# A change to a kernel

A Trainium2 kernel in raw Bass. Each change is traced through the code before it is run; then its result is given, and at the end why.

## The inputs

From the reference program:

~~~python
kernel_name = 'mk_prb_d1_jaxref_r8_b21353'
_drawn_inputs = setup_inputs
def setup_inputs(seed: int=0):
    np.random.seed(seed)
    _w = jnp.asarray
    def _L0_attn_setup():
        import jax, jax.numpy as jnp
        import numpy as np
        import math
        N_EMBED = 256
        N_HEAD = 16
        HEAD_DIM = N_EMBED // N_HEAD // 2
        LAYER = 2
        LAMBDA_INIT = 0.8 - 0.6 * math.exp(-0.3 * (LAYER - 1))
        B, T = (2, 256)
        EPS = 1e-05
        def _causal_sdpa(q, k, v):
            Tq = q.shape[2]
            scale = 1.0 / math.sqrt(q.shape[-1])
            scores = jnp.einsum('bhqd,bhkd->bhqk', q, k) * scale
            mask = jnp.tril(jnp.ones((Tq, Tq), dtype=bool))
            scores = jnp.where(mask, scores, -jnp.inf)
            probs = jax.nn.softmax(scores, axis=-1)
            return jnp.einsum('bhqk,bhkv->bhqv', probs, v)
        key = jax.random.key(seed)
        ks = jax.random.split(key, 7)
        s = 1.0 / math.sqrt(N_EMBED)
        return {'x': jax.random.normal(ks[0], (B, T, N_EMBED), dtype=jnp.float32), 'Wqkv': jax.random.normal(ks[1], (N_EMBED, 3 * N_EMBED), dtype=jnp.float32) * s, 'Wproj': jax.random.normal(ks[2], (N_EMBED, N_EMBED), dtype=jnp.float32) * s, 'lambda_q1': jax.random.normal(ks[3], (HEAD_DIM,), dtype=jnp.float32) * 0.1, 'lambda_k1': jax.random.normal(ks[4], (HEAD_DIM,), dtype=jnp.float32) * 0.1, 'lambda_q2': jax.random.normal(ks[5], (HEAD_DIM,), dtype=jnp.float32) * 0.1, 'lambda_k2': jax.random.normal(ks[6], (HEAD_DIM,), dtype=jnp.float32) * 0.1}
    _L0_attn_in = _L0_attn_setup()
    def _L0_ffn_setup():
        import jax, jax.numpy as jnp
        import numpy as np
        BF16 = jnp.bfloat16
        E4M3 = jnp.float8_e4m3fn
        FEATURES = 256
        HIDDEN = 1024
        B, S = (4, 256)
        def _qdot(x, w, out_dtype=BF16):
            return jnp.dot(x.astype(E4M3), w.astype(E4M3), preferred_element_type=out_dtype)
        key = jax.random.key(seed)
        k1, k2, k3 = jax.random.split(key, 3)
        x = jax.random.normal(k1, (B, S, FEATURES), dtype=BF16)
        w_gating = jax.random.normal(k2, (2, FEATURES, HIDDEN), dtype=jnp.float32) / np.sqrt(FEATURES)
        w_linear = jax.random.normal(k3, (HIDDEN, FEATURES), dtype=jnp.float32) / np.sqrt(HIDDEN)
        return {'x': x, 'w_gating': w_gating, 'w_linear': w_linear}
    _L0_ffn_in = _L0_ffn_setup()
    _d = {'L0_attn_x': _L0_attn_in['x'], 'L0_attn_Wqkv': _L0_attn_in['Wqkv'], 'L0_attn_Wproj': _L0_attn_in['Wproj'], 'L0_attn_lambda_q1': _L0_attn_in['lambda_q1'], 'L0_attn_lambda_k1': _L0_attn_in['lambda_k1'], 'L0_attn_lambda_q2': _L0_attn_in['lambda_q2'], 'L0_attn_lambda_k2': _L0_attn_in['lambda_k2'], 'L0_ffn_w_gating': _L0_ffn_in['w_gating'], 'L0_ffn_w_linear': _L0_ffn_in['w_linear']}
    _x0 = _d['L0_attn_x']
    _d['L0_attn_x'] = jax.random.normal(jax.random.fold_in(jax.random.key(seed), 1), (1, 1024, 256), dtype=_x0.dtype)
    del _x0
    return _d
def setup_inputs(seed=0):
    import zlib
    import numpy as np
    out = dict(_drawn_inputs(seed))
    spreads = {}
    factors = {'L0_attn_lambda_k1': 41.885, 'L0_attn_lambda_q2': 6.881, 'L0_attn_lambda_k2': 4.014}
    for name, (base, spread) in spreads.items():
        noise = np.random.default_rng([zlib.crc32(name.encode()), seed]).standard_normal(out[name].shape)
        drawn = base * np.exp(spread * noise) if base else spread * noise
        out[name] = jnp.asarray(drawn.astype(out[name].dtype))
    for name, factor in factors.items():
        out[name] = (out[name] * factor).astype(out[name].dtype)
    return out
~~~

## The kernel

This version passes the check below. Parts that the changes do not touch are left out, as marked.

~~~python
import math
from contextlib import ExitStack
import concourse.bass as bass
from concourse import mybir
ALU = mybir.AluOpType
ACT = mybir.ActivationFunctionType
AX_X = mybir.AxisListType.X
F32 = mybir.dt.float32
BF16 = mybir.dt.bfloat16
FP8 = mybir.dt.float8e4
I32 = mybir.dt.int32
F32R = mybir.dt.float32r
P = 128
T = 1024
C = 256
TB = T // P
KC = C // P
HEADS = 16
DK = 8
DV = 16
HG = 4
J = 4
BR = 2
GROUPS = HG * BR
HID = 1024
# ... lines 26 to 32 stand in the diff
SCALE = 1.0 / math.sqrt(DK)
# ... lines 34 to 79 stand in the diff
    def mark(self, ins):
        ins.then_inc(self.sem, 1)
        self.n += 1
    def wait(self):
        self.eng.wait_ge(self.sem, self.n)
    def step(self, ins):
# ... lines 86 to 93 stand in the diff
        def sem(name):
            return ctx.enter_context(nc.semaphore(name))
        ps = ctx.enter_context(nc.psum_tensor("ps", [P, 8, HALF], F32))
        probs = sb("probs", [P, KEPT * J, HALF], F32)
        arena = probs[:, :, :].rearrange("p s u -> p (s u)")
        taken = [0]
        def early(words):
            at = taken[0]
# ... lines 102 to 109 left out
        early(T)
        gated = early(T).bitcast(BF16).rearrange("p (r n) -> p r n", r=RING)
        y = arena[:, 4 * T:6 * T].rearrange("p (b c) -> p b c", b=TB)
# ... lines 113 to 118 stand in the diff
        x8 = area8[:, 8 * T:10 * T].rearrange("p (k t) -> p k t", k=KC)
# ... lines 120 to 127 stand in the diff
        xn_t = sb("xn_t", [P, KC, T], F32)
        fin = xn_t[:, :, :].rearrange("p k t -> p (k t)").rearrange("p (b g d) -> p b g d", b=32, g=HG)
        x_sb = sb("x_sb", [P, TB, C], F32)
        w_p = sb("w_p", [P, 2, C], F32)
        ffn = sb("ffn", [P, TB // 2, HALF], BF16)
        parts = sb("parts", [P, 4, 2, T], F32R)
        parts_f32 = parts[:, :, :, :].bitcast(F32)
        attn2 = parts_f32[:, 0, 0, 0:256].rearrange("p (b d) -> p b d", d=DV)
# ... lines 136 to 142 stand in the diff
        mean_var = sb("mean_var", [P, TB, 2], F32)
        rstd = sb("rstd", [P, 3, TB], F32)
        lam_in = sb("lam_in", [P, 4, DK], F32)
        lam_w = sb("lam_w", [P, 16], F32)
        lam_junk = sb("lam_junk", [P, 2, DK], F32)
# ... lines 148 to 160 stand in the diff
        m_dram = nc.dram_tensor("m_parts", [BR, HG * J, NPART, T], BF16, kind="Internal").ap()
        x_in = [sem(f"x_in{b}") for b in range(TB // 2)]
        wq_in, wg_in, wl_in, wp_in, lam_in_s = (sem(n) for n in (
            "wq_in", "wg_in", "wl_in", "wp_in", "lam_in_s"))
        ident_set, causal_set, v_ones, ones_set, picks_set = (sem(n) for n in (
            "ident_set", "causal_set", "v_ones", "ones_set", "picks_set"))
        dve_own, pool_own, dve_general0, dve_went_on = (sem(n) for n in (
            "dve_own", "pool_own", "dve_general0", "dve_went_on"))
# ... lines 169 to 176 stand in the diff
        squared, norms_ready, norms_taken = (sem(n) for n in ("squared", "norms_ready", "norms_taken"))
        round_ready, round_taken = sem("round_ready"), sem("round_taken")
        flag_ready, shift_ready = sem("flag_ready"), sem("shift_ready")
        st_in = [sem(f"stack{g}_in") for g in range(GROUPS)]
        full_ready, one_ready, row_scores, row_taken, max_ready, max_t, max_split, m_written = (
            [sem(f"{n}{br}") for br in range(BR)] for n in (
                "full_ready", "one_ready", "row_scores", "row_taken", "max_ready", "max_t", "max_split", "m_written"))
        m_in = [[sem(f"m_in{br}_{s}") for s in range(2)] for br in range(BR)]
        scores_ready, exp_done, masked = sem("scores_ready"), sem("exp_done"), sem("masked")
        o_ready, o_taken = sem("o_ready"), sem("o_taken")
        ms_ready, rms_ready, out_t_ready, y_ready, y_added, y_copied, y_out = (sem(n) for n in (
            "ms_ready", "rms_ready", "out_t_ready", "y_ready", "y_added", "y_copied", "y_out"))
# ... lines 189 to 196 stand in the diff
                for k in range(KC):
                    sp.dma_start(w_gate[:, g, k, :], w_gating[g, k * P:(k + 1) * P, :]).then_inc(wg_in, 16)
            for n, v in enumerate((lq1, lk1, lq2, lk2)):
                sp.dma_start(lam_in[:, n, :], v.partition_broadcast(P)).then_inc(lam_in_s, 16)
            sp.dma_start(w_lin, w_linear.rearrange("(c p) n -> p c n", p=P)).then_inc(wl_in, 16)
# ... lines 202 to 206 left out
            def stack(g):
                br, hg = g // HG, g % HG
                for c in range(4):
                    sp.dma_start(q_st[c:P:4, g % STACKS, :].bitcast(F32),
                                 parts_f32[32 * hg:32 * hg + 32, 2 * br, c % 2, :]).then_inc(st_in[g], 16)
                    sp.dma_start(k_st[c:P:4, g % STACKS, :].bitcast(F32),
                                 parts_f32[32 * hg:32 * hg + 32, 2 * br + 1, c // 2, :]).then_inc(st_in[g], 16)
            def maxima(g):
                br, hg = g // HG, g % HG
                for j in range(J):
# ... lines 217 to 223 stand in the diff
            for g in range(STACKS):
                stack(g)
            sp.wait_ge(flag_ready, 1)
            large1 = sp.value_load(flag[0:1, 0:1], min_val=0, max_val=1)
            with sp.If(large1 == 1):
                sp.wait_ge(max_split[0], 1)
                sp.dma_start(m_dram[0], max_parts).then_inc(m_written[0], 16)
# ... lines 231 to 237 stand in the diff
            with sp.If(large1 == 0):
                for i in range(HG):
                    second(i)
            sp.wait_ge(flag_ready, 2)
            large2 = sp.value_load(flag[0:1, 1:2], min_val=0, max_val=1)
            with sp.If(large2 == 1):
                sp.wait_ge(max_split[1], 1)
                sp.dma_start(m_dram[1], max_parts).then_inc(m_written[1], 16)
# ... lines 246 to 270 stand in the diff
                own.step(pool.memset(v, 1.0))
                own.step(pool.affine_select(out=v, in_=v, pattern=[[0, 4], [-J * DK, HG], [-DK, J]],
                                            compare_op=ALU.is_ge, fill=0.0, base=0, channel_multiplier=1))
                pool.affine_select(out=v, in_=v, pattern=[[0, 4], [J * DK, HG], [DK, J]], compare_op=ALU.is_ge,
                                   fill=0.0, base=DK - 1, channel_multiplier=-1).then_inc(picks_set, 1)
            def square_of(u):
                i, h = QK_UNITS[u]
                cols = slice(h * HALF, (h + 1) * HALF)
# ... lines 279 to 284 stand in the diff
                    pool.tensor_copy(w_gate8[:, g, k, :], w_gate[:, g, k, :], saturate=False).then_inc(w8_ready, 1)
# ... lines 286 to 322 stand in the diff
            def turned(h):
                act.wait_ge(xt_ready, h + 1)
# ... lines 325 to 332 left out
            def square_of(u):
                i, h = QK_UNITS[u]
                cols = slice(h * HALF, (h + 1) * HALF)
                act.wait_ge(hi_ready, u + 1)
                act.activation(squares[:, i, cols], parts_f32[:, i, 0, cols], ACT.Square).then_inc(squared, 1)
# ... lines 338 to 343 left out
            turned(1)
            square_of(1)
# ... lines 346 to 352 stand in the diff
                upper(u)
                square_of(u)
            for n in range(len(FFN)):
# ... lines 356 to 358 left out
                act.activation(gated[:, n % RING, :], ps[:, 2 * PAIR[n], :], ACT.Gelu_apprx_tanh
                               ).then_inc(gelu_ready, 1)
# ... lines 361 to 393 stand in the diff
        def _(dve):
# ... lines 395 to 401 stand in the diff
                    own.mark(dve.bn_aggr(mean_var[:, b, :], stats[:, b, :]))
                own.wait()
                dve.tensor_scalar(rstd[:, 0, 4 * h:4 * h + 4], mean_var[:, 4 * h:4 * h + 4, 1], EPS, None, ALU.add
# ... lines 405 to 456 left out
            def maxima(br):
# ... lines 458 to 472 left out
                with dve.Fori(0, HG) as i:
                    for j in range(J):
                        dve.tensor_scalar(k_one, full[:, 1, :], picks[:, 0, bass.ds(i * (BR * J) + j, 1)],
                                          None, ALU.mult).then_inc(one_ready[br], 1)
                        for b in range(TB):
                            w = j * TB + b
                            keys = P * (b + 1)
                            dve.wait_ge(row_scores[br], i * (J * TB) + w + 1)
                            dve.wait_ge(row_taken[br], i * (J * TB) + w + 1)
                            dve.sem_inc(dve_went_on, 1)
# ... lines 483 to 489 stand in the diff
                dve.wait_ge(max_t[br], 1)
                high = ps[0:HG * J, 4:6, :].rearrange("p b n -> p (b n)")
# ... lines 492 to 500 left out
            def take(g, h):
                dve.wait_ge(o_ready, 2 * g + h + 1)
                dve.transpose(o_t[:, h, :, :].rearrange("p b w -> p (b w)"), ps[:, 6, :]).then_inc(o_taken, 1)
            def divide(g, h):
                b = slice(16 * h, 16 * h + 16)
                attn = attn1[:, g, b, :] if g < HG else attn2
                dve.wait_ge(o_taken, 2 * g + h + 1)
                own.step(dve.reciprocal(r_sum[:, b], o_t[:, h, :, DV]))
                own.step(dve.tensor_tensor(attn, o_t[:, h, :, 0:DV],
                                           r_sum[:, b].unsqueeze(2).broadcast_to([P, 16, DV]), ALU.mult))
# ... lines 511 to 536 left out
                              fin[:, 16 * h:16 * h + 16, 2 * p:2 * p + 2, :].rearrange("p b g d -> p b (g d)")
                              ).then_inc(out_t_ready, 1)
# ... lines 539 to 547 stand in the diff
                dve.tensor_copy(parts[:, i, 0, h * HALF:(h + 1) * HALF], ps[:, 7, :]).then_inc(hi_ready, 1)
                rest(u, 7)
            def norm_round(r):
                dve.wait_ge(round_ready, r + 1)
                dve.tensor_reduce(norm_most[:, 1, r:r + 1], ps[:, 7, :], AX_X, ALU.max).then_inc(round_taken, 1)
            def down(b):
                dve.wait_ge(down_ready, b + 1)
                dve.tensor_copy(ffn[:, b, :], ps[:, 7, :]).then_inc(ffn_out, 1)
# ... lines 556 to 584 stand in the diff
                maxima(1)
            def add(b):
                dve.wait_ge(res_ready, b // 2 + 1)
                dve.wait_ge(y_ready, b // 2 + 1)
                dve.tensor_tensor(y[:, b:b + 2, :].rearrange("p b c -> p (b c)"), ps[:, Y_BANK[b], :],
                                  x_sb[:, b:b + 2, :].rearrange("p b c -> p (b c)"), ALU.add).then_inc(y_added, 1)
            all_of, first, last = slice(0, 32), slice(0, 16), slice(16, 32)
            down(0)
            own.step(difference(0, 0))
            down(1)
            own.step(difference(0, 1))
# ... lines 596 to 603 stand in the diff
            turn_back(0, 0)
            turn_back(0, 1)
# ... lines 606 to 622 left out
        def _(pe):
            pe.wait_ge(ident_set, 1)
            def transposes(h):
                for b in range(4 * h, 4 * h + 4):
                    pe.wait_ge(xn_ready, b + 1)
                    for k in range(KC):
                        ins = pe.transpose(ps[:, 2 * h + k, (b % 4) * P:(b % 4 + 1) * P],
# ... lines 630 to 673 left out
            for n, (h, c) in enumerate(FFN):
# ... lines 675 to 687 left out
                for g in range(2):
                    for k in range(KC):
                        ins = pe.matmul(ps[:, 2 * PAIR[n] + g, :], w_gate8[:, g, k, c * P:(c + 1) * P],
                                        x8[:, k, h * HALF:(h + 1) * HALF], start=(k == 0), stop=(k == KC - 1))
                ins.then_inc(up_ready, 1)
            def beside(n):
                for b in V_AT.get(n, ()):
                    if n == 0:
                        pe.wait_ge(hidden_ready, len(FFN))
                    if b >= 6:
                        pe.wait_ge(v_out, 4)
                    project_values(b, 7 - (b // 2 + 1) % 2)
                if n in QK_AT:
# ... lines 701 to 719 stand in the diff
                    if n == min(DOWN_AT):
                        pe.wait_ge(wl8_ready, 1)
                        pe.wait_ge(round_taken, 4)
                    if b >= 2 and b % 2 == 0 and first == 0:
                        pe.wait_ge(ffn_out, b // 2)
                    for c in range(first, end):
                        ins = pe.matmul(ps[:, 7, (b % 2) * C:(b % 2 + 1) * C], hidden[:, c, b * P:(b + 1) * P],
# ... lines 727 to 729 left out
            def row_maxima(br):
                pe.wait_ge(full_ready[br], 2)
                with pe.Fori(0, HG) as i:
                    for j in range(J):
                        pe.wait_ge(one_ready[br], i * J + j + 1)
                        for b in range(TB):
                            w = j * TB + b
                            pe.wait_ge(row_taken[br], i * (J * TB) + w + 1)
                            for h in range(b // 4 + 1):
                                n = min(HALF, P * (b + 1) - h * HALF)
                                ins = pe.matmul(ps[:, 2 * (w % 2) + h, 0:n], full[:, 0, b * P:(b + 1) * P],
                                                k_one[:, h * HALF:h * HALF + n], start=True, stop=True)
                            ins.then_inc(row_scores[br], 1)
                pe.wait_ge(max_ready[br], HG)
                for b in range(TB):
                    ins = pe.transpose(ps[0:HG * J, 4 + b // 4, (b % 4) * P:(b % 4 + 1) * P], max_all[:, b, :],
                                       ident[:, :])
                ins.then_inc(max_t[br], 1)
# ... lines 748 to 805 stand in the diff
                ins = pe.matmul(ps[:, Y_BANK[b], at:at + C], out_t[:, p, b * P:(b + 1) * P], w_p[:, p, :],
                                start=(p == 0 and at == 0), stop=(p == 1), skip_group_check=True)
                if p == 1 and (alone or b % 2 == 1):
                    ins.then_inc(y_ready, 1)
            def residual(b):
# ... lines 811 to 845 stand in the diff
                pe.wait_ge(res_ready, TB // 2)
                for b in range(4, TB):
# ... lines 848 to 876 left out
def kernel(**inputs):
# ... lines 878 to 882 left out
    for name in _INS:
        a = np.ascontiguousarray(inputs[name])
        arrays[name] = a
        args.append(nc.dram_tensor(name, a.shape, mybir.dt.from_np(a.dtype), kind="ExternalInput").ap())
# ... lines 887 to 890 left out
~~~

## The check

Each version is built for the chip and then run in the instruction-level simulator with its race detector on. The run must end, and the outputs must be finite and agree with the reference within bounds. A version can fail by a data race, a semaphore race, a deadlock, NaN or inf, wrong values, a read of memory that it has not written, or a refusal by the build. The simulator fills memory that was never written with NaN and refuses most reads of bytes that still belong to an earlier tile.

## Change 1, to the kernel above

~~~diff
--- before.py
+++ after.py
@@ -26,7 +26,7 @@
 HC = HID // P
 HALF = 512
 NPART = 3
-VW = 32
+VW = DV + 1
 RING = 4
 EPS = 1e-5
 LAMBDA_INIT = 0.8 - 0.6 * math.exp(-0.3)
@@ -34,46 +34,71 @@
 NEG = -3.0e38
 MARGIN = 1.02
 SAFE = 40.0
+MINOR = P // 2
+def diagonal(at, a, c):
+    b, d = a + 1, c + 1
+    return [(at, b, FULL, b * P, MINOR), (at + 64, d, FULL, d * P, MINOR),
+            (at + 128, b, EARLY, b * P + MINOR, MINOR), (at + 128, a, EARLY, a * P, MINOR),
+            (at + 192, d, EARLY, d * P + MINOR, MINOR), (at + 192, c, EARLY, c * P, MINOR),
+            (at + 256, a, FULL, a * P + MINOR, MINOR), (at + 320, c, FULL, c * P + MINOR, MINOR)]
+FULL, EARLY = 0, 1
 CHUNKS = [
-    [(0, 4, 0)], [(3, 1, 384), (1, 3, 128)], [(2, 2, 256), (6, 2, 768)], [(0, 4, 512)], [(4, 4, 512)],
-    [(1, 4, 512)], [(7, 1, 896), (5, 3, 640)], [(2, 4, 512)], [(3, 4, 512)],
+    [(0, 0, diagonal(0, 0, 2) + [(384, 2, FULL, 384, 128)])],
+    [(0, 0, [(0, 0, FULL, 128, 384), (384, 1, FULL, 256, 128)])],
+    [(0, 0, [(0, 1, FULL, 384, 128)]), (0, 1, [(128, 4, FULL, 640, 384)])],
+    [(0, 1, [(0, 0, FULL, 512, 512)])],
+    [(0, 1, [(0, 1, FULL, 512, 512)])],
+    [(0, 1, [(0, 2, FULL, 512, 512)])],
+    [(0, 1, [(0, 3, FULL, 512, 512)])],
+    [(0, 1, diagonal(0, 4, 6) + [(384, 6, FULL, 896, 128)])],
+    [(0, 1, [(0, 5, FULL, 768, 256)]), (1, 0, [(256, 1, FULL, 256, 256)])],
+    [(1, 0, diagonal(0, 0, 2) + [(384, 2, FULL, 384, 128)])],
+    [(1, 0, [(0, 0, FULL, 128, 384)]), (1, 1, [(384, 6, FULL, 896, 128)])],
+    [(1, 1, diagonal(0, 4, 6) + [(384, 5, FULL, 768, 128)])],
+    [(1, 1, [(0, 0, FULL, 512, 512)])],
+    [(1, 1, [(0, 1, FULL, 512, 512)])],
+    [(1, 1, [(0, 2, FULL, 512, 512)])],
+    [(1, 1, [(0, 3, FULL, 512, 512)])],
+    [(1, 1, [(0, 4, FULL, 640, 384), (384, 5, FULL, 896, 128)])],
 ]
-DIAGONALS = {0: [0], 1: [0, 128], 2: [0, 256], 4: [0], 6: [0, 128]}
+MASKED = (0, 7, 9, 11)
+OPENS = ((0, 0), (2, 1), (8, 1), (10, 1))
+CLOSES = ((2, 0), (8, 0), (10, 0), (16, 0))
 NC = len(CHUNKS)
-ITEMS = NC * J
-PER_UNIT = 3
-STEPS = ITEMS // PER_UNIT
-UNITS = GROUPS * STEPS
-BRANCH = HG * STEPS
+PAIRS = GROUPS // 2
+ALL = PAIRS * NC
+ITEMS = ALL * J
+STARTS = list(range(0, ITEMS // 2, 3)) + [ITEMS // 2] + list(range(ITEMS // 2 + 2, ITEMS, 3)) + [ITEMS]
+UNITS = len(STARTS) - 1
+BRANCH = UNITS // 2
 KEPT = 6
 STACKS = 4
-MIXED, LAST = 2, 8
 QK_UNITS = [(0, 0), (1, 0), (0, 1), (1, 1), (2, 0), (3, 0), (2, 1), (3, 1)]
 FFN = [(h, c) for h in range(2) for c in range(HC)]
 PAIR = [2, 3, 0, 1, 2, 3, 0, 1, 2, 0, 1, 3, 0, 1, 2, 3]
 QK_BANK = (4, 5, 0, 1)
 NORM_BANK = (7, 4, 2, 3)
 WARM_UP = 18
-Y_BANK = (7, 7, 0, 0, 1, 2, 3, 4)
+Y_BANK = (7, 7, 5, 5, 0, 1, 2, 3)
 V_AT = {0: (2,), 1: (3,), 2: (4,), 3: (5,), 4: (6,), 5: (7,)}
-QK_AT = {8: (4, 0, 0, 256), 9: (4, 0, 256, 256), 13: (4, 1, 0, 512), 17: (5, 0, 0, 512), 20: (5, 1, 0, 256),
-         21: (5, 1, 256, 256), 25: (6, 0, 0, 512), 29: (6, 1, 0, 512), 32: (7, 0, 0, 256), 33: (7, 0, 256, 256),
-         37: (7, 1, 0, 512)}
-NORM_AT = {23: 0, 31: 1, 39: 2, 41: 3}
-DOWN_AT = {44: (0, 0, 4), 45: (0, 4, 8), 49: (1, 0, 8), 56: (2, 0, 4), 57: (2, 4, 8), 61: (3, 0, 8), 65: (4, 0, 8),
-           68: (5, 0, 4), 69: (5, 4, 8), 73: (6, 0, 8), 79: (7, 0, 4), 80: (7, 4, 8)}
-def last_unit(chunk):
-    return (chunk * J + J - 1) // PER_UNIT
-def due(g, c):
-    if g < GROUPS - 2:
-        late = 5
-    elif g < GROUPS - 1:
-        late = 4
-    else:
-        late = (3, 3, 3, 3, 3, 2, 2, 2, 2)[c]
-    return g * STEPS + last_unit(c) + late
-def diagonals_until(g, c):
-    return g * len(DIAGONALS) + sorted(DIAGONALS).index(c) + 1
+QK_AT = {8: (4, 0, 0, 512), 13: (4, 1, 0, 512), 21: (5, 0, 0, 512), 25: (5, 1, 0, 512), 29: (6, 0, 0, 512),
+         32: (6, 1, 0, 512), 37: (7, 0, 0, 512), 39: (7, 1, 0, 512)}
+NORM_AT = {17: 0, 28: 1, 35: 2, 42: 3}
+DOWN_AT = {47: (0, 0, 8), 50: (1, 0, 8), 54: (2, 0, 8), 58: (3, 0, 8), 62: (4, 0, 8), 66: (5, 0, 8), 70: (6, 0, 8),
+           74: (7, 0, 8)}
+LATER = {20: 6, 26: 6, **{k: 4 for k in range(57, 63)}, 63: 3, 64: 3, 65: 3, 66: 2, 67: 2}
+def unit_of(item):
+    return max(n for n in range(UNITS) if STARTS[n] <= item)
+def last_unit(k):
+    return unit_of(k * J + J - 1)
+def due(k):
+    return last_unit(k) + LATER.get(k, 5)
+def ends(g):
+    return last_unit(g // 2 * NC + (8, 16)[g % 2])
+def begins(g):
+    return unit_of((g // 2 * NC + (0, 8)[g % 2]) * J)
+def masks_until(k):
+    return 2 * (k // NC * len(MASKED) + MASKED.index(k % NC) + 1)
 class Own:
     def __init__(self, eng, sem):
         self.eng, self.sem, self.n = eng, sem, 0
@@ -86,8 +111,9 @@
         self.mark(ins)
         self.wait()
 def diff_attention_ffn_kernel(nc, x, w_qkv, w_proj, lq1, lk1, lq2, lk2, w_gating, w_linear, out):
-    x_rows = x[0].rearrange("(b p) c -> p b c", p=P)
-    out_rows = out[0].rearrange("(b p) c -> p b c", p=P)
+    x_rows = x[0].rearrange("(i m p) c -> p i m c", m=4, p=MINOR)
+    out_rows = out[0].rearrange("(i m p) c -> p i m c", m=4, p=MINOR)
+    halves = ((0, slice(0, 4, 3)), (MINOR, slice(1, 3)))
     with ExitStack() as ctx:
         def sb(name, shape, dt):
             return ctx.enter_context(nc.sbuf_tensor(name, shape, dt))
@@ -113,6 +139,8 @@
         full = arena[:, 0:2 * T].rearrange("p (i t) -> p i t", i=2)
         k_one = arena[:, 2 * T:3 * T]
         max_rest = arena[0:HG * J, 3 * T:5 * T].rearrange("p (a t) -> p a t", a=2)
+        max_now = arena[:, 6 * T:6 * T + TB * J].rearrange("p (b j) -> p b j", b=TB)
+        max_all = arena[:, 7 * T:7 * T + TB * HG * J].rearrange("p (b j) -> p b j", b=TB)
         max_junk = arena[:, 5 * T:6 * T].bitcast(BF16).rearrange("p (a t) -> p a t", a=2)
         area8 = sb("area8", [P, 16 * T], FP8)
         hidden = area8[:, 0:8 * T].rearrange("p (c t) -> p c t", c=HC)
@@ -120,8 +148,8 @@
         w_gate8 = area8[:, 10 * T:14 * T].rearrange("p (g k h) -> p g k h", g=2, k=KC)
         w_lin8 = area8[:, 14 * T:16 * T].rearrange("p (c n) -> p c n", c=HC)
         w_q = sb("w_q", [P, KC, 3 * C], F32)
-        causal = sb("causal", [P, T], BF16)
-        o_t = sb("o_t", [P, 2, 16, VW], F32)
+        causal = sb("causal", [P, 2, T], BF16)
+        o_t = sb("o_t", [P, 2, 16, 32], F32)
         attn1 = sb("attn1", [P, HG, 32, DV], F32)
         squares = sb("squares", [P, 4, T], BF16)
         out_t = squares[:, :, :].rearrange("p i t -> p (i t)").bitcast(F32).rearrange("p (h t) -> p h t", h=2)
@@ -136,7 +164,7 @@
         square = parts_f32[:, 0, 0, 256:512].rearrange("p (b d) -> p b d", d=DV)
         q_st = sb("q_st", [P, STACKS, T], F32R)
         k_st = sb("k_st", [P, STACKS, T], F32R)
-        v_all = sb("v_all", [P, HG, TB, J * VW], F32)
+        v_all = sb("v_all", [P, 2, HG, TB, J * VW], F32)
         ident = sb("ident", [P, P], F32)
         picks = sb("picks", [P, BR, P], BF16)
         stats = sb("stats", [P, TB, 6], F32)
@@ -148,13 +176,11 @@
         neg_lam = sb("neg_lam", [P, 1], F32)
         norm_most = sb("norm_most", [P, BR, 6], F32)
         bounds = sb("bounds", [P, 2, 32], F32)
-        shift = sb("shift", [P, BR, 2, GROUPS], F32)
+        shift = sb("shift", [P, BR, 2, 1], F32)
         flag = sb("flag", [1, 2], I32)
         r_sum = sb("r_sum", [P, 32], F32)
         newton = sb("newton", [P, 4, HG * 32], F32)
         halved = sb("halved", [P, HG * 32], I32)
-        max_now = sb("max_now", [P, TB, J], F32)
-        max_all = sb("max_all", [P, TB, HG * J], F32)
         max_parts = squares[0:HG * J, 0:NPART, :]
         m_now = sb("m_now", [P, 2, T], BF16)
         ones = sb("ones", [P, P], BF16)
@@ -169,8 +195,8 @@
         dve_general = [dve_general0, sem("dve_general1")]
         var_ready, root_ready, xn_ready, xt_ready, xt_out, x8_ready = (sem(n) for n in (
             "var_ready", "root_ready", "xn_ready", "xt_ready", "xt_out", "x8_ready"))
-        qk_ready, hi_ready, low_ready, v_ready, v_out = (sem(n) for n in (
-            "qk_ready", "hi_ready", "low_ready", "v_ready", "v_out"))
+        qk_ready, hi_ready, low_ready, v_ready, v_out, early_out, zeros_set = (sem(n) for n in (
+            "qk_ready", "hi_ready", "low_ready", "v_ready", "v_out", "early_out", "zeros_set"))
         w8_ready, wl8_ready, up_ready, gelu_ready, hidden_ready, down_ready, ffn_out, res_ready = (sem(n) for n in (
             "w8_ready", "wl8_ready", "up_ready", "gelu_ready", "hidden_ready", "down_ready", "ffn_out", "res_ready"))
         dots_ready, lam_exp = sem("dots_ready"), sem("lam_exp")
@@ -189,8 +215,9 @@
         block = ctx.enter_context(nc.Block())
         @block.sync
         def _(sp):
-            for b in (0, 4):
-                sp.dma_start(x_sb[:, b:b + 2, :], x_rows[:, b:b + 2, :]).then_inc(x_in[b // 2], 16)
+            for i in (0, 2):
+                for p0, rows in halves:
+                    sp.dma_start(x_sb[p0:p0 + MINOR, 2 * i:2 * i + 2, :], x_rows[:, i, rows, :]).then_inc(x_in[i], 16)
             for k in range(KC):
                 sp.dma_start(w_q[:, k, :], w_qkv[k * P:(k + 1) * P, :]).then_inc(wq_in, 16)
             for g in range(2):
@@ -217,7 +244,7 @@
                     sp.dma_start(m_now[32 * j:32 * j + NPART, g % 2, :], m_dram[br, hg * J + j]
                                  ).then_inc(m_in[br][g % 2], 16)
             def second(i):
-                sp.wait_ge(scores_ready, STEPS * (i + 1))
+                sp.wait_ge(scores_ready, ends(i) + 1)
                 sp.wait_ge(low_ready, 8)
                 stack(HG + i)
             sp.wait_ge(low_ready, 4)
@@ -231,7 +258,7 @@
                 sp.wait_ge(m_written[0], 16)
                 for g in range(HG):
                     if g >= 2:
-                        sp.wait_ge(scores_ready, STEPS * (g - 1))
+                        sp.wait_ge(scores_ready, ends(g - 2) + 1)
                     maxima(g)
                 for i in range(HG):
                     second(i)
@@ -246,25 +273,28 @@
                 sp.wait_ge(m_written[1], 16)
                 for g in range(HG, GROUPS):
                     if g >= HG + 2:
-                        sp.wait_ge(scores_ready, STEPS * (g - 1))
+                        sp.wait_ge(scores_ready, ends(g - 2) + 1)
                     maxima(g)
             for n, b in enumerate((0, 2, 4)):
                 sp.wait_ge(y_added, n + 1)
                 if b == 4:
                     sp.wait_ge(y_copied, 1)
-                sp.dma_start(out_rows[:, b:b + 2, :], y[:, b:b + 2, :]).then_inc(y_out, 16)
+                for p0, rows in halves:
+                    sp.dma_start(out_rows[:, b // 2, rows, :], y[p0:p0 + MINOR, b:b + 2, :]).then_inc(y_out, 16)
             sp.wait_ge(y_added, 4)
-            sp.dma_start(out_rows[:, 7, :], y[:, 7, :]).then_inc(y_out, 16)
-            sp.wait_ge(y_out, 16 * 5)
+            for p0, rows in ((0, 3), (MINOR, 2)):
+                sp.dma_start(out_rows[:, 3, rows, :], y[p0:p0 + MINOR, 7, :]).then_inc(y_out, 16)
+            sp.wait_ge(y_out, 16 * 10)
         @block.gpsimd
         def _(pool):
             own = Own(pool, pool_own)
             own.step(pool.memset(ident[:, :], 0.0))
             pool.affine_select(out=ident[:, :], in_=ident[:, :], pattern=[[-1, P]], compare_op=ALU.not_equal,
                                fill=1.0, base=0, channel_multiplier=1).then_inc(ident_set, 1)
-            own.step(pool.memset(v_all[:, :, :, :], 0.0))
-            pool.memset(v_all[:, :, :, :].rearrange("p g b (j w) -> p (g b j) w", j=J)[:, :, DV:DV + 1], 1.0
+            pool.memset(v_all[:, FULL, :, :, :].rearrange("p g b (j w) -> p (g b j) w", j=J)[:, :, DV:DV + 1], 1.0
                         ).then_inc(v_ones, 1)
+            own.step(pool.memset(v_all[:, EARLY, :, :, :], 0.0))
+            pool.sem_inc(zeros_set, 1)
             own.step(pool.memset(picks[:, :, :], 0.0))
             for br in range(BR):
                 v = picks[:, br, :].rearrange("p (c g s j) -> p c g s j", c=4, g=HG, s=BR)[:, :, :, br, :]
@@ -279,6 +309,7 @@
                 pool.wait_ge(hi_ready, u + 1)
                 pool.tensor_tensor(squares[:, i, cols], parts_f32[:, i, 0, cols], parts_f32[:, i, 0, cols], ALU.mult
                                    ).then_inc(squared, 1)
+                pool.wait_ge(squared, u + 1)
             pool.wait_ge(wg_in, 64)
             for k in range(KC):
                 for g in range(2):
@@ -286,37 +317,44 @@
             pool.wait_ge(wl_in, 16)
             pool.tensor_copy(w_lin8, w_lin, saturate=False).then_inc(wl8_ready, 1)
             pool.memset(ones[:, :], 1.0).then_inc(ones_set, 1)
-            own.step(pool.memset(causal[:, :], 0.0))
-            pool.affine_select(out=causal[:, T - P:T], in_=causal[:, T - P:T], pattern=[[-1, P]],
-                               compare_op=ALU.is_ge, fill=NEG, base=0, channel_multiplier=1
-                               ).then_inc(causal_set, 1)
-            def mask(g, c):
-                starts = DIAGONALS[c]
-                at = (g * NC + c) % KEPT * J
-                pool.wait_ge(exp_done, g * STEPS + last_unit(c) + 1)
-                heads = probs[:, at:at + J, :]
-                if len(starts) == 1:
-                    blocks, pattern = heads[:, :, 0:P], [[0, J], [1, P]]
-                else:
-                    blocks = heads[:, :, 0:2 * starts[1]].rearrange("p j (k s) -> p j k s", k=2)[:, :, :, 0:P]
-                    pattern = [[0, J], [0, 2], [1, P]]
-                pool.affine_select(out=blocks, in_=blocks, pattern=pattern, compare_op=ALU.is_ge,
-                                   fill=0.0, base=0, channel_multiplier=-1).then_inc(masked, 1)
+            own.step(pool.memset(causal[:, :, :], 0.0))
+            own.step(pool.memset(causal[0:MINOR, 0, T - MINOR:T], NEG))
+            own.step(pool.memset(causal[MINOR:P, 1, T - P:T - MINOR], NEG))
+            for p0 in (0, MINOR):
+                own_half = causal[p0:p0 + MINOR, :, T - P + p0:T - P + p0 + MINOR]
+                own.step(pool.affine_select(out=own_half, in_=own_half, pattern=[[0, 2], [-1, MINOR]],
+                                            compare_op=ALU.is_ge, fill=NEG, base=0, channel_multiplier=1))
+            pool.sem_inc(causal_set, 1)
+            def mask(k):
+                at = k % KEPT * J
+                pool.wait_ge(exp_done, last_unit(k) + 1)
+                for p0, first in ((0, 0), (MINOR, P)):
+                    strips = probs[p0:p0 + MINOR, at:at + J, first:first + 4 * MINOR].rearrange(
+                        "p j (s u) -> p j s u", s=4)
+                    pool.affine_select(out=strips, in_=strips, pattern=[[0, J], [0, 4], [1, MINOR]],
+                                       compare_op=ALU.is_ge, fill=0.0, base=0, channel_multiplier=-1
+                                       ).then_inc(masked, 1)
+                    pool.wait_ge(masked, masks_until(k) - (p0 == 0))
             def residual(b):
                 pool.wait_ge(ffn_out, b + 1)
                 both = x_sb[:, 2 * b:2 * b + 2, :].rearrange("p b c -> p (b c)")
                 pool.tensor_tensor(both, both, ffn[:, b, :], ALU.add).then_inc(res_ready, 1)
-            for g in range(GROUPS):
-                for c in sorted(DIAGONALS):
-                    mask(g, c)
-                    if (g, c) in ((1, 2), (1, 6), (2, 6), (3, 2)):
-                        square_of(4 + ((1, 2), (1, 6), (2, 6), (3, 2)).index((g, c)))
-                    if (g, c) in ((4, 4), (5, 2), (6, 0), (7, 0)):
-                        residual(((4, 4), (5, 2), (6, 0), (7, 0)).index((g, c)))
+                pool.wait_ge(res_ready, b + 1)
+            for k in range(ALL):
+                if k % NC not in MASKED:
+                    continue
+                if k in (11, 24):
+                    square_of((4, 6)[(11, 24).index(k)])
+                mask(k)
+                if k in (17, 28):
+                    square_of((5, 7)[(17, 28).index(k)])
+                if k in (41, 43, 51, 58):
+                    residual((41, 43, 51, 58).index(k))
         @block.scalar
         def _(act):
-            for b in (2, 6):
-                act.dma_start(x_sb[:, b:b + 2, :], x_rows[:, b:b + 2, :]).then_inc(x_in[b // 2], 16)
+            for i in (1, 3):
+                for p0, rows in halves:
+                    act.dma_start(x_sb[p0:p0 + MINOR, 2 * i:2 * i + 2, :], x_rows[:, i, rows, :]).then_inc(x_in[i], 16)
             def root(h):
                 act.wait_ge(var_ready, h + 1)
                 act.activation(rstd[:, 1, 4 * h:4 * h + 4], rstd[:, 0, 4 * h:4 * h + 4], ACT.Sqrt).then_inc(root_ready, 1)
@@ -346,7 +384,7 @@
             act.wait_ge(v_ones, 1)
             act.wait_ge(v_ready, 1)
             for b in range(2):
-                act.activation(v_all[:, :, b, :].rearrange("p g (j w) -> p g j w", j=J)[:, :, :, 0:DV],
+                act.activation(v_all[:, FULL, :, b, :].rearrange("p g (j w) -> p g j w", j=J)[:, :, :, 0:DV],
                                ps[:, 6, b * C:(b + 1) * C].rearrange("p (g j d) -> p g j d", g=HG, j=J),
                                ACT.Copy).then_inc(v_out, 1)
             for u in (2, 3):
@@ -361,33 +399,32 @@
             act.wait_ge(dots_ready, 2)
             act.activation(lam_w[:, 2:4], lam_w[:, 0:2], ACT.Exp).then_inc(lam_exp, 1)
             for n in range(UNITS):
-                br, hg, at = n // BRANCH, n // STEPS % HG, n * PER_UNIT % (KEPT * J)
+                br, at, many = n // BRANCH, STARTS[n] % (KEPT * J), STARTS[n + 1] - STARTS[n]
                 if n % BRANCH == 0:
                     act.wait_ge(shift_ready, br + 1)
-                if n * PER_UNIT < KEPT * J and at + PER_UNIT > KEPT * J - 2:
+                if STARTS[n] < KEPT * J and at + many > KEPT * J - 2:
                     act.wait_ge(hidden_ready, len(FFN))
                 act.wait_ge(scores_ready, n + 1)
-                act.activation(probs[:, at:at + PER_UNIT, :].rearrange("p s u -> p (s u)"),
-                               ps[:, 3 * (n % 2):3 * (n % 2) + 3, :].rearrange("p b n -> p (b n)"),
-                               ACT.Exp, bias=shift[:, br, 1, hg * BR + br:hg * BR + br + 1], scale=SCALE
-                               ).then_inc(exp_done, 1)
+                act.activation(probs[:, at:at + many, :].rearrange("p s u -> p (s u)"),
+                               ps[:, 3 * (n % 2):3 * (n % 2) + many, :].rearrange("p b n -> p (b n)"),
+                               ACT.Exp, bias=shift[:, br, 1, :], scale=SCALE).then_inc(exp_done, 1)
             act.wait_ge(ms_ready, 1)
             act.activation(newton[:, 3, 112:128], newton[:, 0, 112:128], ACT.Sqrt).then_inc(rms_ready, 1)
             for b in (4, 6):
                 act.wait_ge(y_ready, b - 1)
                 act.activation(y[:, b, :], ps[:, Y_BANK[b], 0:C], ACT.Copy).then_inc(y_copied, 1)
             act.wait_ge(y_copied, 2)
-            act.dma_start(out_rows[:, 6, :], y[:, 6, :]).then_inc(y_out, 16)
+            for p0, rows in ((0, 0), (MINOR, 1)):
+                act.dma_start(out_rows[:, 3, rows, :], y[p0:p0 + MINOR, 6, :]).then_inc(y_out, 16)
         def bound(dve, own, br):
             most, bounds_t = norm_most[:, br, :], bounds[:, 1, :]
             own.step(dve.tensor_tensor(most[:, 4:5], most[:, 0:1], most[:, 1:2], ALU.add))
             own.step(dve.tensor_scalar(bounds[:, 0, :], most[:, 4:5].broadcast_to([P, 32]), -0.5 * MARGIN, None,
                                        ALU.mult))
             own.step(dve.transpose(bounds_t, bounds[:, 0, :]))
-            own.step(dve.tensor_reduce(most[0:1, 5:6], bounds_t[0:1, :], AX_X, ALU.min))
-            own.step(dve.tensor_scalar(most[0:1, 5:6], most[0:1, 5:6], -SAFE / SCALE, -1.0, ALU.is_ge, ALU.mult))
+            own.step(dve.tensor_reduce(shift[:, br, 0, :], bounds_t, AX_X, ALU.min))
+            own.step(dve.tensor_scalar(most[0:1, 5:6], shift[0:1, br, 0, :], -SAFE / SCALE, -1.0, ALU.is_ge, ALU.mult))
             dve.tensor_scalar(flag[0:1, br:br + 1], most[0:1, 5:6], 1.0, None, ALU.add).then_inc(flag_ready, 1)
-            own.step(dve.tensor_reduce(shift[:, br, 0, :], bounds_t.rearrange("p (g j) -> p g j", j=J), AX_X, ALU.min))
             dve.tensor_scalar(shift[:, br, 1, :], shift[:, br, 0, :], SCALE, -SAFE, ALU.mult, ALU.max
                               ).then_inc(shift_ready, 1)
         @block.vector
@@ -395,7 +432,7 @@
             own = Own(dve, dve_own)
             def stats_of(h):
                 for b in range(4 * h, 4 * h + 4):
-                    dve.wait_ge(x_in[b // 2], 16)
+                    dve.wait_ge(x_in[b // 2], 32)
                     own.mark(dve.bn_stats(stats[:, b, :], x_sb[:, b, :]))
                 own.wait()
                 for b in range(4 * h, 4 * h + 4):
@@ -483,7 +520,7 @@
                             dve.tensor_tensor_reduce(
                                 out=max_junk[:, w % 2, 0:keys],
                                 in0=ps[:, 2 * (w % 2):2 * (w % 2) + 2, :].rearrange("p b n -> p (b n)")[:, 0:keys],
-                                in1=causal[:, T - keys:T], scale=1.0, scalar=NEG, op0=ALU.add, op1=ALU.max,
+                                in1=causal[:, b % 2, T - keys:T], scale=1.0, scalar=NEG, op0=ALU.add, op1=ALU.max,
                                 accum_out=max_now[:, b, j:j + 1]).then_inc(row_taken[br], 1)
                     dve.wait_ge(row_taken[br], i * (J * TB) + J * TB + 2)
                     dve.tensor_copy(max_all[:, :, bass.ds(i * J, J)], max_now[:, :, :]).then_inc(max_ready[br], 1)
@@ -539,9 +576,15 @@
             def values_in(b):
                 dve.wait_ge(v_ready, b // 2 + 1)
                 for e in range(2):
-                    dve.tensor_copy(v_all[:, :, b + e, :].rearrange("p g (j w) -> p g j w", j=J)[:, :, :, 0:DV],
+                    dve.tensor_copy(v_all[:, FULL, :, b + e, :].rearrange("p g (j w) -> p g j w", j=J)[:, :, :, 0:DV],
                                     ps[:, 7 - (b // 2 + 1) % 2, e * C:(e + 1) * C].rearrange(
                                         "p (g j d) -> p g j d", g=HG, j=J)).then_inc(v_out, 1)
+            def early_values(b):
+                dve.wait_ge(v_out, b + 4)
+                for p0 in (0, MINOR):
+                    first = b + p0 // MINOR
+                    dve.tensor_copy(v_all[p0:p0 + MINOR, EARLY, :, first:first + 3:2, :],
+                                    v_all[p0:p0 + MINOR, FULL, :, first:first + 3:2, :]).then_inc(early_out, 1)
             def split(u):
                 i, h = QK_UNITS[u]
                 dve.wait_ge(qk_ready, u + 1)
@@ -556,29 +599,34 @@
             def keep(i, h):
                 take(i, h)
                 divide(i, h)
-            for b in (2, 4, 6):
-                values_in(b)
+            values_in(2)
+            early_values(0)
+            values_in(4)
+            values_in(6)
+            early_values(4)
             dve.wait_ge(lam_exp, 1)
             own.step(dve.tensor_tensor(lam_w[:, 4:5], lam_w[:, 3:4], lam_w[:, 2:3], ALU.subtract))
             own.step(dve.tensor_scalar(neg_lam[:, :], lam_w[:, 4:5], -LAMBDA_INIT, None, ALU.add))
             keep(0, 0)
             split(4)
             keep(0, 1)
+            norm_round(0)
             keep(1, 0)
             split(5)
-            norm_round(0)
             keep(1, 1)
-            split(6)
             norm_round(1)
             keep(2, 0)
+            split(6)
+            norm_round(2)
+            take(2, 1)
             split(7)
-            norm_round(2)
-            keep(2, 1)
+            divide(2, 1)
+            take(3, 0)
             norm_round(3)
             dve.wait_ge(round_taken, 4)
             longest(1)
             bound(dve, own, 1)
-            keep(3, 0)
+            divide(3, 0)
             keep(3, 1)
             dve.wait_ge(flag_ready, 2)
             with dve.If(dve.value_load(flag[0:1, 1:2], min_val=0, max_val=1) == 1):
@@ -596,8 +644,8 @@
             own.step(difference(1, 0))
             down(2)
             own.step(difference(1, 1))
+            down(3)
             own.step(difference(2, 0))
-            down(3)
             inverse_root(slice(0, 64))
             scale_by_root(0, all_of)
             scale_by_root(1, all_of)
@@ -701,19 +749,15 @@
                     u, k, at, wide = QK_AT[n]
                     if n == min(QK_AT):
                         pe.wait_ge(v_out, TB)
-                    elif (k, at) == (0, 0):
-                        pe.wait_ge(low_ready, u)
-                        if u >= 6:
-                            pe.wait_ge(round_taken, u - 5)
+                    elif k == 0:
+                        pe.wait_ge(round_taken, u - 4)
                     ins = queries_keys(u, 7, k, at, wide)
                     if k == KC - 1 and at + wide == HALF:
                         ins.then_inc(qk_ready, 1)
                 if n in NORM_AT:
                     r = NORM_AT[n]
                     pe.wait_ge(squared, 4 + r + 1)
-                    pe.wait_ge(low_ready, (6, 7, 8, 8)[r])
-                    if r == 3:
-                        pe.wait_ge(round_taken, r)
+                    pe.wait_ge(low_ready, 4 + r + 1)
                     norms(4 + r, 7).then_inc(round_ready, 1)
                 if n in DOWN_AT:
                     b, first, end = DOWN_AT[n]
@@ -748,58 +792,66 @@
                 pe.wait_ge(ones_set, 1)
                 pe.wait_ge(max_split[br], 1)
             def scores(n, general):
-                g, u = n // STEPS, n % STEPS
-                if u == 0:
-                    pe.wait_ge(st_in[g], 8 * 16)
-                    if general:
-                        pe.wait_ge(m_in[g // HG][g % 2], 16 * J * (g % HG // 2 + 1))
+                for g in range(GROUPS):
+                    if begins(g) == n:
+                        pe.wait_ge(st_in[g], 8 * 16)
+                        if general:
+                            pe.wait_ge(m_in[g // HG][g % 2], 16 * J * (g % HG // 2 + 1))
                 if n == 0:
                     pe.wait_ge(hidden_ready, 14)
                 if n == 1:
                     pe.wait_ge(hidden_ready, 15)
                 if n >= 2:
                     pe.wait_ge(exp_done, n - 1)
-                items = [((PER_UNIT * u + e) // J, (PER_UNIT * u + e) % J, 3 * (n % 2) + e) for e in range(PER_UNIT)]
-                for p in range(2):
-                    for c, j, bank in items:
-                        if p == len(CHUNKS[c]):
-                            continue
-                        kb, wide, q0 = CHUNKS[c][p]
-                        at = p * CHUNKS[c][0][1] * P
-                        rows, queries = slice(32 * j, 32 * j + 32), slice(q0, q0 + wide * P)
-                        ins = pe.matmul(ps[:, bank, at:at + wide * P], k_st[rows, g % STACKS, kb * P:(kb + 1) * P],
-                                        q_st[rows, g % STACKS, queries], start=True, stop=not general)
-                        if general:
-                            rows = slice(32 * j, 32 * j + NPART)
-                            ins = pe.matmul(ps[:, bank, at:at + wide * P], ones[rows, :], m_now[rows, g % 2, queries],
-                                            start=False, stop=True)
+                heads = []
+                for e, item in enumerate(range(STARTS[n], STARTS[n + 1])):
+                    k, j = item // J, item % J
+                    heads.append([(2 * (k // NC) + gi, j, 3 * (n % 2) + e, piece)
+                                  for gi, _, pieces in CHUNKS[k % NC] for piece in pieces])
+                for p in range(max(len(h) for h in heads)):
+                    for h in heads:
+                        if p < len(h):
+                            ins = score(*h[p], general)
                 ins.then_inc(scores_ready, 1)
-            def product(g, c, at, kb, wide, q0, start):
-                slot = (g * NC + c) % KEPT * J
-                for j in range(J):
-                    ins = pe.matmul(ps[32 * j:32 * j + 32, 6, q0 % HALF:q0 % HALF + wide * P],
-                                    v_all[:, g % HG, kb, 32 * j:32 * j + 32], probs[:, slot + j, at:at + wide * P],
-                                    start=start, stop=False, skip_group_check=True)
+            def score(g, j, bank, piece, general):
+                at, kb, part, q0, wide = piece
+                rows, queries = slice(32 * j, 32 * j + 32), slice(q0, q0 + wide)
+                keys = MINOR if part == EARLY and kb % 2 == 0 else P
+                out = ps[0:keys, bank, at:at + wide]
+                ins = pe.matmul(out, k_st[rows, g % STACKS, kb * P:kb * P + keys], q_st[rows, g % STACKS, queries],
+                                start=True, stop=not general)
+                if general:
+                    rows = slice(32 * j, 32 * j + NPART)
+                    ins = pe.matmul(out, ones[rows, 0:keys], m_now[rows, g % 2, queries], start=False, stop=True)
                 return ins
-            def values(g, c):
-                if c in DIAGONALS:
-                    pe.wait_ge(masked, diagonals_until(g, c))
+            def values(k, part):
+                c, slot = k % NC, k % KEPT * J
+                gi, h, pieces = CHUNKS[c][part]
+                g = 2 * (k // NC) + gi
+                if c in MASKED:
+                    pe.wait_ge(masked, masks_until(k))
                 else:
-                    pe.wait_ge(exp_done, g * STEPS + last_unit(c) + 1)
-                (kb, wide, q0), *more = CHUNKS[c]
-                if g == 0 and c < 2:
-                    pe.wait_ge(v_out, (6, TB)[c])
-                if c == 0 and g > 0:
-                    pe.wait_ge(o_taken, 2 * g)
-                ins = product(g, c, 0, kb, wide, q0, c == 0)
-                if c in (MIXED, LAST):
+                    pe.wait_ge(exp_done, last_unit(k) + 1)
+                if k == 0:
+                    pe.wait_ge(v_ones, 1)
+                    pe.wait_ge(zeros_set, 1)
+                    pe.wait_ge(v_out, 6)
+                    pe.wait_ge(early_out, 2)
+                if k == 2 and part == 1:
+                    pe.wait_ge(v_out, TB)
+                if k == 7:
+                    pe.wait_ge(early_out, 4)
+                first = (c, part) in OPENS
+                if first and (g, h) != (0, 0):
+                    pe.wait_ge(o_taken, 2 * g + h)
+                for at, kb, of, q0, wide in pieces:
+                    for j in range(J):
+                        ins = pe.matmul(ps[32 * j:32 * j + VW, 6, q0 % HALF:q0 % HALF + wide],
+                                        v_all[:, of, g % HG, kb, VW * j:VW * j + VW], probs[:, slot + j, at:at + wide],
+                                        start=first, stop=False, skip_group_check=True)
+                    first = False
+                if (c, part) in CLOSES:
                     ins.then_inc(o_ready, 1)
-                elif more:
-                    product(g, c, wide * P, *more[0], False)
-            def second_half(g):
-                first, (kb, wide, q0) = CHUNKS[MIXED]
-                pe.wait_ge(o_taken, 2 * g + 1)
-                product(g, MIXED, first[1] * P, kb, wide, q0, True)
             def project(b, p):
                 alone = b >= 4
                 at = 0 if alone else b % 2 * C
@@ -811,35 +863,33 @@
                 pe.matmul(ps[:, Y_BANK[b], 0:C], ident[:, :], x_sb[:, b, :], start=False, stop=False,
                           skip_group_check=True)
             def values_due(n, first, end):
-                for g in range(first, end):
-                    for c in range(NC):
-                        if due(g, c) == n:
-                            values(g, c)
-                        if c == MIXED and due(g, c) + 1 == n:
-                            second_half(g)
+                for k in range(first, end):
+                    for part in range(len(CHUNKS[k % NC])):
+                        if due(k) + part == n:
+                            values(k, part)
             def attention(br, general):
                 n0 = br * BRANCH
                 if br == 1 and general:
-                    for n in range(n0, n0 + STEPS):
-                        values_due(n, 0, HG)
+                    for n in range(n0, n0 + 10):
+                        values_due(n, 0, ALL // 2)
                     row_maxima(1)
                 elif general:
                     row_maxima(0)
                 for n in range(n0, n0 + BRANCH):
                     scores(n, general)
-                    values_due(n, HG if general and br == 1 else 0, GROUPS)
+                    values_due(n, ALL // 2 if general and br == 1 else 0, ALL)
                     beside(n)
-                    if n == UNITS - 2:
+                    if n == UNITS - 1:
                         pe.wait_ge(wp_in, 16 * 8)
                         pe.wait_ge(ffn_out, TB // 2)
                         pe.wait_ge(out_t_ready, 2)
                         for b in (0, 1):
                             project(b, 0)
             def ending():
-                values_due(UNITS, 0, GROUPS)
+                values_due(UNITS, 0, ALL)
                 for b in (2, 3):
                     project(b, 0)
-                values_due(UNITS + 1, 0, GROUPS)
+                values_due(UNITS + 1, 0, ALL)
                 pe.wait_ge(out_t_ready, 3)
                 for b in range(4):
                     project(b, 1)
~~~

### Trace

**Step 1. Hunks in order.**
- `VW` 32→17. New `diagonal`, `CHUNKS` (17 per pair of groups), `STARTS`, `due`, `ends`, `begins`, `masks_until`, beside-tables and `Y_BANK`.
- `x_rows`/`out_rows` split tokens into 64-row quarters, loaded and stored by halves.
- `max_now`, `max_all` move to the arena; `causal` and `v_all` gain a copy; `o_t` stays 32 wide; `shift` shrinks.
- New semaphores `early_out`, `zeros_set`.
- SP: two DMAs per `x_in`, `ends` waits, ten output DMAs.
- Pool: `v_all` memsets, causal halves, two-part masks, moved squares and residuals.
- ACT: units of `many` items, one bias column.
- DVE: one shift per branch, `early_values`, reordered takes.
- PE: piecewise `scores`, `values`, `values_due`, projection one unit later.

**Step 2. Space.** Large buffers: probs 49152, area8 16384, w_q 6144, causal 4096, o_t 4096, attn1 8192, squares 8192, xn_t 8192, x_sb 8192, w_p 2048, ffn 4096, parts 32768, q_st and k_st 32768, v_all 2·4·8·68·4 = 17408: 201728. The rest (newton 2048, m_now 4096, ident, picks, bounds and so on) is about 9004. The total, 210732, is under the about 208 KiB which the Trainium skill's SBUF page gives as usable. Lines 102 to 109 are unseen; the visible `early` slices lie in `arena`.

**Step 3. Token order.** `slice(0, 4, 3)` gives partitions 0-63 quarters 0 and 3; `slice(1, 3)` gives 64-127 quarters 1 and 2. An odd block therefore has its later half in the low partitions. In `diagonal`, odd `b` FULL at `b*P` is quarter 3 against both quarters, triangle in the low half. EARLY at `b*P + MINOR` is quarter 2, triangle in the high half. Even `a` EARLY is quarter 0, low half; FULL at `a*P + MINOR` needs the triangle high. Pool masks columns 0-255 on low partitions and 128-383 on high ones: exactly these.

Off the diagonals, group 0's half 0 has block 0 queries 128-511, block 1 256-383 plus 384-511, block 2 384-511. Half 1 has blocks 0-3 whole, 4 from 640, 5 from 768, 6 from 896. Group 1's list gives the same set. Stores undo the order: block 7 goes to quarters 3 and 2, block 6 to 0 and 1. `x_in` 32 is two full DMAs; `y_out` is 6+2+2 = 10 DMAs.

**Step 4. Two pieces share column `at + 128`.** Does one spoil the other? Odd EARLY writes all 128 partitions, then even EARLY overwrites 0-63 (`keys = MINOR`); `p` keeps that order within a head. Each has `start=True`, and in the general form its addition follows inside the same `score`. The two heads' products multiply by EARLY values, zero in the foreign half. All 512 columns by 128 partitions are written, so the exponential reads nothing unwritten. Row tiles `j` go to different banks.

**Step 5. EARLY values.** Does the zero memset race with `early_values`, which waits only on `v_out`? Pool steps past the memset (`own.step`) before it copies `w_gate8` and signals `w8_ready`. DVE has first passed `v_ready` from `beside(1)`, after `beside(0)`, where PE waits `hidden_ready, len(FFN)`, the gated product of matmuls reading `w_gate8`. The `w8_ready` wait itself is in omitted lines; given that the gated path reads those bytes, the order is carried. Blocks: `b=0` waits 4 = ACT's 2 + `values_in(2)`'s 2; `b=4` waits 8. Slices `0:3:2`, `1:4:2`, `4:7:2`, `5:8:2` land right. All 68 FULL words are written: 16 values plus a one per head.

**Step 6. Narrow outputs.** `take` transposes all of bank 6, while products write only partitions 32j to 32j+16. Are the others unwritten? `values_in(4)` reads `7 - (4 // 2 + 1) % 2` = bank 6 whole, which `project_values` filled on 128 partitions; so they hold finite stale values. They reach words 17-31 of `o_t`, while `divide` reads 0-16. The first piece's `start=True` clears each quadrant's bits for the bank; later pieces overwrite or add by column. `values(0)` waits `v_out, 6`, so bank 6 has been read.

**Step 7. Units and the probs ring.** `STARTS` has 93 entries, 92 units, `BRANCH` 46: unit 45 is item 135, unit 46 is 136-137, unit 91 is 270-271. Offsets modulo 24 never wrap inside a unit. Chunk k reuses k-6's slots: its first unit is at least 7 after `last_unit(k-6)`, while due is +5, +6 for part 1. Chunks 20 and 26 at +6 have one part. Scores of the reusing unit are issued after those products, and matmuls complete in order, so `scores_ready` covers it. Last: k=66 due 92, k=67 due 93 = `UNITS + 1`; all are consumed.

**Step 8. Deadlock in the first branch.** PE closes g0h0 at n=8, g0h1 at 16, g1h0 at 19, g1h1 at 27, g2h0 at 31, g2h1 at 39, g3h0 at 42, g3h1 at 50. DVE: `split(4)` (13) sits between 8 and 16; `norm_round(0)` (17); `keep(1,0)` (19); `split(5)` (25); `keep(1,1)` (27); round 1 (28); `keep(2,0)` (31); `split(6)` (32); round 2 (35); `take(2,1)` (39); `split(7)` (39); `take(3,0)` (42); round 3 (42). Monotone, and at 39 and 42 values precede `beside`. Pool's `square_of(4)` needs `split(4)`, before mask(11), used at 20; `square_of(6)` needs unit 32, before mask(24), used at 38. `square_of(7)` after mask(28) needs exponential 38, before PE's wait at 42. No cycle.

**Step 9. Second branch.** `down(0)` needs unit 50; b=2 at 54 waits for it. `difference(0,0)` at 55, `down(1)` at 58, `difference(0,1)` 63, `difference(1,0)` 65, `down(2)` 66, `difference(1,1)` 73, `down(3)` 74, `difference(2,0)` 77: again monotone. At 66 the opening needs `o_taken` 11, met before `down(2)`. Lines 606 to 622 are unseen. Residuals follow masks 41, 43, 51, 58, none blocking a mask that its own `down` needs. `masks_until` gives 1, 2 for k=0 and 2·16 = 32 for k=62, matching increments.

**Step 10. Shift, ending banks.** One minimum over 32 columns is a safe bound; `picks` repeats each quadrant, so every partition agrees. With these inputs the bound is well within -40/SCALE, so the general path is skipped, including the moved `max_*`. Bank 5 (blocks 2, 3) was last read by unit 89; `scores(91)` waited for `exp_done` 90. Banks 0-3 follow `values(67)`, which waits 92.

**Step 11. Weighing.** No fault found. Riskiest is the EARLY copy over Pool's zeros, closed by `own.step(pool.memset(v_all[:, EARLY, ...]))` ahead of the gate weights. The half-partition `affine_select` relies on counting channels from the operand's start, which the Trainium skill does not say. A pass is expected.

Verdict before the run: it passes the check (chance of passing: 77 in 100).

### Result

The version passed the check. It also gave the right result on a Trainium2 chip.

## Why change 1 passed

A near version failed with a data race:

~~~text
PsumBankConflict: PSUM bank conflict (core 0): PE WRITE(ps) and the earlier DVE READ(ps) both use PSUM bank 6, partitions 0-31, and nothing orders them: the earlier instruction is DVE instruction #73 and engine PE is only synchronized with DVE instructions through #71.
Prior Instruction I-1102 : DVE TensorCopy out=[dt.float32@v_all_set+340:[[4352, 128], [544, 4], [17, 4], [1, 16]]] in=[dt.float32@ps_set+3328:[[4096, 128], [1, 256]]]  update:S[v_out]++1
[cut]
~~~

From that version to this one:

~~~diff
--- before.py
+++ after.py
@@ -836,5 +836,5 @@
                     pe.wait_ge(v_ones, 1)
                     pe.wait_ge(zeros_set, 1)
-                    pe.wait_ge(v_out, 4)
+                    pe.wait_ge(v_out, 6)
                     pe.wait_ge(early_out, 2)
                 if k == 2 and part == 1:
~~~

The first attention product, `values(0, 0)`, overwrites PSUM bank 6, which value blocks 4 and 5 have just used. `values_in(4)` reads bank `7 - (4 // 2 + 1) % 2` = 6, and each of its two copies adds one to `v_out`. ACT's two copies make 2, `values_in(2)` makes 4, and `values_in(4)` makes 5 and 6. `pe.wait_ge(v_out, 6)` therefore holds PE until both bank-6 reads are complete.

The near version waited for 4. Its other DVE wait, `early_out` 2, is met by `early_values(0)`, which stands before `values_in(4)` in DVE's program. The message fits: the DVE read starts at `ps` offset 3328 = 6·512 + 256, the second half of bank 6, and writes `v_all` offset 340 = 5·68, block 5. That is the copy that raises `v_out` to 6. PE's write was ordered with DVE only through #71, and the read is #73. The printed part of the message does not name the PE instruction; the one line that differs is the wait in front of the opening product.

The rule that two engines must not touch one bank and quadrant unordered comes from the message and from the Trainium skill's PSUM page. Before the change, `pe.wait_ge(v_out, (6, TB)[c])` gave the same protection. This version also ran correctly on the chip; the near version on a chip is not run.

The trace in hindsight. The forecast was right. Step 6 decided it: "`values(0)` waits `v_out, 6`, so bank 6 has been read" names the very line the near version weakened.

Step 1 is false where it gives SP "ten output DMAs": SP issues 3·2 + 2 = 8 and ACT the other 2; step 3 counts this correctly as 6+2+2. Step 4 says "The two heads' products" where the code has two pieces of one head: `diagonal` puts both pieces at `at + 128` for every `j`. The other numbers recount.

Steps 2, 5, 9 and 10 rested partly on left-out lines: the `early` slices, the `w8_ready` wait, lines 606 to 622, and the norms. Step 10's claim that the general path is skipped was a guess that the pass does not prove.

The correct chip result settles the doubt about counting `affine_select` channels from the operand's start.

To carry over. When a change reorders producers or adds copies beside a PSUM bank that is handed to a new use, count the semaphore up to the last read of that bank and check that the overwriting engine waits for that number; an earlier copy's semaphore does not cover reads issued after it.
